# A change to a kernel

A Trainium2 kernel in raw Bass. Each change is traced through the code before it is run; then its result is given, and at the end why.

## The inputs

From the reference program:

~~~python
kernel_name = 'mk_prb_d1_jaxref_r4_186c12'
_drawn_inputs = setup_inputs
def setup_inputs(seed: int=0):
    np.random.seed(seed)
    _w = jnp.asarray
    def _L0_attn_setup():
        import jax, jax.numpy as jnp
        import numpy as np
        B, N, DIM, H = (2, 512, 256, 16)
        DH = DIM // H
        SCALE = DH ** (-0.5)
        def _rotary_emb(n, d, dtype):
            inv_freq = 1.0 / 10000.0 ** (jnp.arange(0, d, 2, dtype=jnp.float32) / d)
            freqs = jnp.outer(jnp.arange(n, dtype=jnp.float32), inv_freq)
            return jnp.concatenate([freqs, freqs], axis=-1).astype(dtype)
        def _rotate_half(x):
            x1, x2 = jnp.split(x, 2, axis=-1)
            return jnp.concatenate([-x2, x1], axis=-1)
        def _apply_rotary(freqs, t):
            return t * jnp.cos(freqs) + _rotate_half(t) * jnp.sin(freqs)
        key = jax.random.key(seed)
        ks = jax.random.split(key, 4)
        x = jax.random.normal(ks[0], (B, N, DIM), dtype=jnp.float32)
        Wq = jax.random.normal(ks[1], (DIM, DIM), dtype=jnp.float32) * DIM ** (-0.5)
        Wkv = jax.random.normal(ks[2], (DIM, DIM), dtype=jnp.float32) * DIM ** (-0.5)
        Wout = jax.random.normal(ks[3], (DIM, DIM), dtype=jnp.float32) * DIM ** (-0.5)
        bout = jnp.zeros((DIM,), dtype=jnp.float32)
        return {'x': x, 'Wq': Wq, 'Wkv': Wkv, 'Wout': Wout, 'bout': bout}
    _L0_attn_in = _L0_attn_setup()
    def _L0_ffn_setup():
        import jax, jax.numpy as jnp
        import numpy as np
        DIM = 256
        HIDDEN = 768
        SCALE = 1.0 / 127.0
        def _dequant(w_int, dtype):
            return w_int.astype(dtype) * jnp.asarray(SCALE, dtype)
        key = jax.random.key(seed)
        k_x, k_g, k_u, k_d = jax.random.split(key, 4)
        x = jax.random.normal(k_x, (4, 512, DIM), dtype=jnp.float32)
        w_gate = jax.random.randint(k_g, (HIDDEN, DIM), -127, 128, dtype=jnp.int32)
        w_up = jax.random.randint(k_u, (HIDDEN, DIM), -127, 128, dtype=jnp.int32)
        w_down = jax.random.randint(k_d, (DIM, HIDDEN), -127, 128, dtype=jnp.int32)
        return {'x': x, 'w_gate': w_gate, 'w_up': w_up, 'w_down': w_down}
    _L0_ffn_in = _L0_ffn_setup()
    _d = {'L0_attn_x': _L0_attn_in['x'], 'L0_attn_Wq': _L0_attn_in['Wq'], 'L0_attn_Wkv': _L0_attn_in['Wkv'], 'L0_attn_Wout': _L0_attn_in['Wout'], 'L0_attn_bout': _L0_attn_in['bout'], 'L0_ffn_w_gate': _L0_ffn_in['w_gate'], 'L0_ffn_w_up': _L0_ffn_in['w_up'], 'L0_ffn_w_down': _L0_ffn_in['w_down']}
    _x0 = _d['L0_attn_x']
    _d['L0_attn_x'] = jax.random.normal(jax.random.fold_in(jax.random.key(seed), 1), (4, 1024, 256), dtype=_x0.dtype)
    del _x0
    return _d
def setup_inputs(seed=0):
    import zlib
    import numpy as np
    out = dict(_drawn_inputs(seed))
    spreads = {'L0_attn_bout': (0.0, 0.8)}
    factors = {'L0_attn_Wq': 8.0, 'L0_attn_Wkv': 8.0, 'L0_attn_Wout': 8.0}
    for name, (base, spread) in spreads.items():
        noise = np.random.default_rng([zlib.crc32(name.encode()), seed]).standard_normal(out[name].shape)
        drawn = base * np.exp(spread * noise) if base else spread * noise
        out[name] = jnp.asarray(drawn.astype(out[name].dtype))
    for name, factor in factors.items():
        out[name] = (out[name] * factor).astype(out[name].dtype)
    return out
~~~

## The kernel

This version passes the check below. Parts that the changes do not touch are left out, as marked.

~~~python
from contextlib import ExitStack
import numpy as np
import concourse.bass as bass
from concourse import mybir
ALU = mybir.AluOpType
ACT = mybir.ActivationFunctionType
AX = mybir.AxisListType
F32 = mybir.dt.float32
BF16 = mybir.dt.bfloat16
FP16 = mybir.dt.float16
I32 = mybir.dt.int32
P = 128
BATCH, SEQ, DIM = 4, 1024, 256
HEADS, DH = 16, 16
# ... lines 15 to 18 left out
CHUNK = 512
CT = CHUNK // P
CPB = SEQ // CHUNK
BT = SEQ // P
NCHUNK = BATCH * CPB
KD = DIM // P
KH = HIDDEN // P
HG = HEADS * DH // P
HPG = P // DH
PAIRS = BATCH * HEADS // 2
PPB = HEADS // 2
RING = 4
STEPS = BT
NPART = 2
PROD = 3 * DH
MPARTS = 3
ROWS = PROD + MPARTS
HEAD_ROWS = 64
M_UNIT = (2.0 ** 15, 2.0 ** 5, 1.0)
MAXES = 2 * BT
LEAD = 12
# ... lines 40 to 46 stand in the diff
LAG = 10
TILES_FROM = (LAG - FIRST_SLOT) // RING
LAST = FIRST_SLOT + TURNS * RING
CREDIT = 2
QH = SEQ // CHUNK
# ... lines 52 to 63 stand in the diff
FRONT_AT = {0: 2, 1: 3, 2: 4, 4: 5, 7: 6, 8: 7, 13: 0, 14: 1}
GATE_BANKS = (6, 0)
LEAD_BANK = 2
LEAD_FROM = CPB
UNITS = 2 * LEAD // (NCHUNK - LEAD_FROM)
def build(nc, x, w_q, w_kv, w_out, b_out, w_gate, w_up, w_down, rope, ident, out):
    xt = x.rearrange("b (t p) d -> b p t d", p=P)
    out_t = out.rearrange("b (t p) d -> b p t d", p=P)
    parts_d = nc.dram_tensor("parts_d", [2, BATCH * HEADS, NPART * DH, SEQ], FP16).ap()
    o_d = nc.dram_tensor("o_d", [BATCH, HG, P, SEQ], F32).ap()
    o_heads = o_d.rearrange("b g (h d) (q n) -> (b g h) d q n", d=DH, q=QH)
    inv_d = nc.dram_tensor("inv_d", [BATCH * HEADS, SEQ], F32).ap()
    inv_groups = inv_d.rearrange("(b g h) n -> b g h n", g=HG, h=HPG)
    with ExitStack() as ctx:
        def sb(name, shape, dt):
            return ctx.enter_context(nc.sbuf_tensor(name, shape, dt))
        def sem(name):
            return ctx.enter_context(nc.semaphore(name))
# ... lines 82 to 90 left out
        wqkv = sb("wqkv", [P, KD, 2 * DIM], F32)
        wo = sb("wo", [P, HG, DIM], F32)
        bias = sb("bias", [P, DIM], F32)
        wlast = sb("wlast", [P, DIM], F32)
        x_all = sb("x_all", [P, BATCH * BT, DIM], F32)
        v_all = sb("v_all", [P, BATCH * BT, DIM], F32)
# ... lines 97 to 104 left out
        side = sb("side", [P, 5 * CHUNK + 3 * KH * CHUNK // 2 + KD * HIDDEN], F32)
# ... lines 106 to 114 left out
        int_d = carve(KH * DIM, I32, "p (k n) -> p k n", k=KH)
        xn = carve(CT * DIM, F32, "p (t d) -> p t d", t=CT)
        xnT = carve(KD * CHUNK, F32, "p (k n) -> p k n", k=KD)
        xh = [carve(KD * CHUNK // 2, FP16, "p (k n) -> p k n", k=KD) for _ in range(2)]
        xl = [carve(KD * CHUNK // 2, FP16, "p (k n) -> p k n", k=KD) for _ in range(2)]
        rope_a = [carve(2 * DIM, F32) for _ in range(2)]
        rope_b = [carve(2 * DIM, F32) for _ in range(2)]
        qk = carve(CT * 2 * DIM, F32, "p (t n) -> p t n", t=CT)
        front_room = used[0]
        parts = [carve(NPART * CHUNK // 2, FP16, "p (s n) -> p s n", s=NPART) for _ in range(4)]
# ... lines 125 to 128 left out
        wd = carve(KH * DIM // 2, FP16, "p (k n) -> p k n", side, k=KH)
        gact = [carve(CHUNK, F32, None, side) for _ in range(2)]
        hid = [carve(CHUNK, F32, None, side) for _ in range(3)]
        hh = carve(KH * CHUNK // 2, FP16, "p (k n) -> p k n", side, k=KH)
        hl = carve(KH * CHUNK // 2, FP16, "p (k n) -> p k n", side, k=KH)
        assert used[0] <= side.shape[1]
        qs = [sb(f"qs{i}", [P, SEQ], FP16) for i in range(RING)]
        ks = [sb(f"ks{i}", [P, SEQ], FP16) for i in range(RING)]
        negmax = [sb(f"negmax{i}", [P, QH, 2, BT], F32) for i in range(2)]
# ... lines 138 to 144 left out
        probs = [carve(CHUNK, F32) for _ in range(PBUF * PER_STEP)]
        vstage = [carve(2 * BT * 2 * DH, F32, "p (a k n) -> p a k n", a=2, k=BT) for _ in range(2)]
        osb = [carve(CHUNK, F32) for _ in range(2)]
# ... lines 148 to 152 left out
        res = [carve(DIM, F32) for _ in range(2)]
        assert used[0] <= front_room
        used[0] = 0
        olast = [carve(HG * CHUNK, F32, "p (g n) -> p g n", side, g=HG) for _ in range(2)]
        ilast = [carve(HG * CHUNK, F32, "p (g n) -> p g n", side, g=HG) for _ in range(2)]
        rlast = carve(BT * DIM, F32, "p (t d) -> p t d", side, t=BT)
        recip = carve(CT * PER_STEP, F32, "p (c j) -> p c j", side, c=CT)
        onorm = carve(CHUNK, F32, None, side)
        assert used[0] <= side.shape[1]
        ps = ctx.enter_context(nc.psum_tensor("ps", [P, 8, CHUNK], F32))
# ... lines 163 to 208 left out
        max_scores = sem("max_scores")
        max_done = sem("max_done")
        rowmax_done = sem("rowmax_done")
        msplit = sem("msplit")
        msplit_done = sem("msplit_done")
        mturned = sem("mturned")
        mrows_done = sem("mrows_done")
        m_in = [sem(f"m_in{i}") for i in range(RING)]
        scores_done = sem("scores_done")
# ... lines 218 to 223 stand in the diff
        inv_stored = [sem(f"inv_stored{i}") for i in range(2)]
        tile_in = [sem(f"tile_in{i}") for i in range(2)]
        divided = sem("divided")
        wout_done = sem("wout_done")
        wout_copied = sem("wout_copied")
        late_done = sem("late_done")
        res_done = sem("res_done")
        res_free = [sem(f"res_free{i}") for i in range(2)]
        front_in = sem("front_in")
# ... lines 233 to 244 left out
        block = ctx.enter_context(nc.Block())
        def bank_proj(t):
            return ps[:, t, :]
        def bank_gate(j):
            return ps[:, GATE_BANKS[j % 2], :]
        def bank_up(j):
            return ps[:, GATE_BANKS[j % 2] + 1, :]
        def bank_x(k):
            return ps[:, 4 + k, :]
        def bank_turn(g):
            return ps[:, 4 + g, :]
        def bank_down(c, t):
            if c < NCHUNK - 1:
                return ps[:, 4 + t // 2, (t % 2) * DIM:(t % 2 + 1) * DIM]
            return ps[:, 4 + t, 0:DIM]
# ... lines 260 to 275 stand in the diff
                c = b * CPB + s
                for g in range(4):
                    sp.wait_ge(lo_done, 4 * c + g + 1)
                    for k in range(NPART):
                        dst = parts_d[g // HG, bass.ds((b * HG + g % HG) * HPG, HPG), k * DH:(k + 1) * DH,
                                      s * CHUNK:(s + 1) * CHUNK]
                        sp.dma_start(dst, parts[g][:, k, :]).then_inc(parts_stored[g], 16)
            def load_pair(p, ring):
# ... lines 284 to 286 left out
                for a in range(2):
                    top = HEAD_ROWS * a
                    q = parts_d[0, bass.ds(2 * p + a, 1), :, :].rearrange("o r n -> (o r) n")
                    k = parts_d[1, bass.ds(2 * p + a, 1), :, :].rearrange("o r n -> (o r) n")
                    for tile, first, part in ((qs, 0, q[0:DH, :]), (qs, DH, q), (ks, 0, k), (ks, 2 * DH, k[0:DH, :])):
                        n = part.shape[0]
                        sp.dma_start(tile[ring][top + first:top + first + n, :], part).then_inc(stacks_in[ring], 16)
            def load_mrows(p, slot):
                sp.wait_ge(mrows_done, p + 1)
                n = MPARTS * BT
                for a in range(2):
                    top = HEAD_ROWS * a + PROD
# ... lines 299 to 305 stand in the diff
                    half, a = j // 2, j % 2
                    sp.dma_start(o_heads[bass.ds(2 * p + a, 1), :, half, :].rearrange("o d n -> (o d) n"),
                                 osb[slot % 2][32 * j:32 * j + DH, :]).then_inc(o_stored[slot % 2], 16)
            def store_inv(p, slot):
                sp.wait_ge(inv_done, p + 1)
                for half in range(QH):
                    tok = slice(half * CHUNK, (half + 1) * CHUNK)
                    sp.dma_start(inv_d[bass.ds(2 * p, 2), tok], invs[slot % 2][half * HEAD_ROWS:(half + 1) * HEAD_ROWS, :]
# ... lines 314 to 322 left out
            def store_res(b, t, n, k):
                if isinstance(n, int) and n >= LOOP_TILES:
# ... lines 325 to 327 left out
                sp.dma_start(out_t[bass.ds(b, 1), :, bass.ds(t, 1), :].rearrange("o p t d -> p (o t d)"),
                             res[k]).then_inc(res_free[k], 16)
# ... lines 330 to 334 left out
            sp.dma_start(wqkv[:, :, 0:DIM], w_q.rearrange("(k p) n -> p k n", p=P)).then_inc(wqkv_in, 16)
            sp.dma_start(wqkv[:, :, DIM:], w_kv.rearrange("(k p) n -> p k n", p=P)).then_inc(wqkv_in, 16)
# ... lines 337 to 340 left out
            sp.dma_start(bias[:, :], b_out.rearrange("(o n) -> o n", o=1).to_broadcast((P, DIM))).then_inc(bias_in, 16)
# ... lines 342 to 348 left out
            for j in range(PER_STEP):
# ... lines 350 to 352 left out
            for i in range(RING):
                for a in range(2):
                    top = HEAD_ROWS * a + PROD
                    sp.dma_start(ks[i][top:top + MPARTS, :], unit_rows[:, :]).then_inc(units_in, 16)
# ... lines 357 to 364 left out
            def load_last(g, landed):
                rows = P if g == 0 else BACK_ROWS
                for k in range(CPB):
                    tok = slice(k * CHUNK, (k + 1) * CHUNK)
                    sp.dma_start(olast[k][0:rows, g, :], o_d[BATCH - 1, g, 0:rows, tok]).then_inc(landed, 16)
                    src = inv_groups[BATCH - 1, g, 0:rows // DH, tok]
                    sp.dma_start(ilast[k][0:rows, g, :], src.unsqueeze(1).to_broadcast((rows // DH, DH, CHUNK))
                                 ).then_inc(landed, 16)
            def slot(p, j, load, rows, tiles):
                for b, t, n, k in tiles:
                    sp.wait_ge(divided, CREDIT + n - 1)
                    if n is tiles[0][2]:
                        m = (j + 1) % 2
                        sp.wait_ge(inv_stored[m], 16 * QH * ((p - 3 - m) // 2 + 1))
                    load_tile(b, t, k)
                if p == PAIRS - 2:
                    sp.wait_ge(inv_stored[0], 16 * QH * (PAIRS - RING) // 2)
                    load_last(0, front_in)
                if load:
                    if not isinstance(p, int) or p >= 2:
                        sp.wait_ge(scores_done, QH * STEPS * (p - 1))
                    load_pair(p + 2, (j + 2) % RING)
                if not isinstance(p, int) or p >= 1:
                    store_o(p - 1, j - 1)
                if not isinstance(p, int) or p >= 1:
                    store_inv(p - 1, j - 1)
                for b, t, n, k in tiles:
                    store_res(b, t, n, k)
                if rows:
                    load_mrows(p + 1, j + 1)
            for p in range(FIRST_SLOT):
                slot(p, p, True, True, [])
            for i in range(TILES_FROM):
                for j in range(FIRST_SLOT, FIRST_SLOT + RING):
                    slot(i * RING + j, j, True, True, [])
            for i in range(TURNS - TILES_FROM):
                for j in range(RING):
                    tile = (i // 2, i % 2 * RING + j, i * RING + j, j % 2)
                    slot(i * RING + LAG + j, LAG + j, True, True, [tile])
            def tile_of(n):
                return n // BT, n % BT, n, n % 2
            p = PAIRS - 2
            slot(p, p, False, True, [tile_of(p - LAG)])
            p = PAIRS - 1
            sp.wait_ge(divided, CREDIT + p - LAG - 1)
            load_tile(*tile_of(p - LAG)[0:2], (p - LAG) % 2)
            sp.wait_ge(divided, CREDIT + p - LAG)
            load_tile(*tile_of(p - LAG + 1)[0:2], (p - LAG + 1) % 2)
            store_o(p - 1, p - 1)
            sp.wait_ge(divided, CREDIT + p - LAG + 1)
            load_tile(*tile_of(p - LAG + 2)[0:2], (p - LAG + 2) % 2)
            store_inv(p - 1, p - 1)
            store_res(*tile_of(p - LAG))
            for k in range(2):
                sp.wait_ge(inv_stored[k], 16 * QH * (PAIRS // 2 - k))
# ... lines 420 to 422 left out
            for k in range(4):
                two = slice(2 * k, 2 * k + 2)
# ... lines 425 to 429 left out
        @block.tensor
        def _(pe):
            def turn_x(c):
# ... lines 433 to 435 left out
                for k in range(KD):
                    for t in range(CT):
                        mm = pe.transpose(bank_x(k)[:, t * P:(t + 1) * P], xn[:, t, k * P:(k + 1) * P], identf[:, :])
                        if c + k + t == 0:
                            mm.then_inc(wout_done, CREDIT)
                    mm.then_inc(xT_ready, 1)
            def project(c):
                pe.wait_ge(xT_copied, 2 * KD * (c + 1))
                for t in range(CT):
# ... lines 445 to 449 left out
                    for k in range(KD):
                        mm = pe.matmul(bank_proj(t), xnT[:, k, t * P:(t + 1) * P], wqkv[:, k, :],
                                       start=(k == 0), stop=(k == KD - 1))
                    mm.then_inc(proj_done, 1)
            def gate_up(c, j):
# ... lines 455 to 461 left out
                elif j == 1:
# ... lines 463 to 466 left out
                for w, bank, done in ((wg, bank_gate(j), gate_done), (wu, bank_up(j), up_done)):
                    n = 0
                    for k in range(KD):
                        for xp in (xh[c % 2], xl[c % 2]):
                            mm = pe.matmul(bank, w[:, k, j * P:(j + 1) * P], xp[:, k, :],
                                           start=(n == 0), stop=(n == 2 * KD - 1))
                            n += 1
                    mm.then_inc(done, 1)
            def turn_qk(c):
# ... lines 476 to 478 left out
                else:
                    pe.wait_ge(mrows_done, 1)
                for g in range(4):
# ... lines 482 to 484 left out
                    for t in range(CT):
                        mm = pe.transpose(bank_turn(g)[:, t * P:(t + 1) * P], qk[:, t, g * P:(g + 1) * P], identf[:, :])
                    mm.then_inc(turned, 1)
            def down(c, t):
# ... lines 489 to 493 left out
                for n in range(2 * KH):
                    hp = (hh, hl)[n // KH]
                    mm = pe.matmul(bank_down(c, t), hp[:, n % KH, t * P:(t + 1) * P], wd[:, n % KH, :],
                                   start=(n == 0), stop=(n == 2 * KH - 1))
                mm.then_inc(down_done, 1)
# ... lines 499 to 514 left out
            def lead(n):
                pl, kt, h = n // MAXES, n % MAXES // 2, n % 2
                if n % MAXES == 0:
                    pe.wait_ge(stacks_in[pl], 16 * 8)
                pe.wait_ge(max_done, n)
                for a in range(2):
                    top = HEAD_ROWS * a
                    mm = pe.matmul(ps[:, LEAD_BANK + a, :], qs[pl][top:top + PROD, kt * P:(kt + 1) * P],
                                   ks[pl][top:top + PROD, h * CHUNK:(h + 1) * CHUNK], start=True, stop=True)
                mm.then_inc(max_scores, 1)
            def turn_max(p, slot_of, before, bank):
                pe.wait_ge(msplit_done, p + 1)
                pe.wait_ge(*before)
                pe.transpose(ps[:, bank, 0:P // 2].bitcast(FP16), mparts[slot_of % 2][:, :], identh[:, :]
                             ).then_inc(mturned, 1)
# ... lines 530 to 534 left out
            pe.matmul(ps[:, 7, 0:2], onesf[:, :], wmax[:, :], start=True, stop=True).then_inc(wsum_done, 1)
            for c in range(NCHUNK):
# ... lines 537 to 545 left out
                    turn_x(c + 1)
                else:
                    pe.wait_ge(identh_ready, 1)
                    turn_max(0, 0, (y_done, CT * c), 4)
                units = lead_units(c)
                for j in range(2, KH):
                    if units:
                        if j == 2:
                            pe.wait_ge(rope_read, CT * (c + 1))
# ... lines 555 to 561 stand in the diff
                if isinstance(turn, int) and turn + ls == 0:
# ... lines 563 to 588 stand in the diff
                last = part in (WHOLE, 1)
# ... lines 590 to 598 stand in the diff
                n = MAXES * p + k
                if k == 0:
                    pe.wait_ge(stacks_in[ring], 16 * 8 * (turn + pl // RING + 1))
                if not isinstance(n, int) or n >= 2:
                    pe.wait_ge(max_done, n - 1)
                for a in range(2):
                    top = HEAD_ROWS * a
                    mm = pe.matmul(ps[:, 2 * h + a, :], qs[ring][top:top + PROD, kt * P:(kt + 1) * P],
                                   ks[ring][top:top + PROD, h * CHUNK:(h + 1) * CHUNK], start=True, stop=True)
                mm.then_inc(max_scores, 1)
            def project_tile(n, k, bank):
                pe.wait_ge(divided, CREDIT + n + 1)
                for g in range(HG):
                    mm = pe.matmul(ps[:, bank, 0:DIM], atile[k][:, g, :], wo[:, g, :], start=(g == 0), stop=(g == HG - 1))
                mm.then_inc(wout_done, 1)
            def last_out(t):
                return ps[:, t // 2, (t % 2) * DIM:(t % 2 + 1) * DIM]
            def project_front(t):
                if t == 0:
                    pe.wait_ge(late_done, (BATCH - 1) * BT - LOOP_TILES)
                pe.matmul(last_out(t), olast[t // CT][:, 0, t % CT * P:(t % CT + 1) * P], wo[:, 0, :],
                          start=(t % 2 == 0), stop=False)
# ... lines 621 to 647 stand in the diff
                        if slot in LATE_AT:
                            n = LATE_AT[slot]
                            pe.wait_ge(late_done, n - LOOP_TILES)
# ... lines 651 to 660 stand in the diff
            for t in range(CT):
                down_rest(last, t)
            pe.wait_ge(units_in, 16 * 2 * RING)
            for ls in range(FIRST):
                step(0, ls)
# ... lines 666 to 684 stand in the diff
                               sum_rows, start=True, stop=True)
            mm.then_inc(sums_turned, 1)
            for t in range(2, CT):
                project_back(t)
            pe.wait_ge(inverted, 1)
            for c in range(CT):
                for j in range(PER_STEP):
                    mm = pe.matmul(ps[32 * j:32 * j + 32, 5, c * P:(c + 1) * P],
                                   recip[:, c, j:j + 1].to_broadcast((P, 32)), identf[:, :], start=True, stop=True)
            mm.then_inc(spread, 1)
            for t in range(CT, BT):
                project_back(t)
            pe.wait_ge(wlast_in, 16 * PER_STEP)
            pe.wait_ge(normed, 1)
            for t in range(BT):
                rows = slice(t // CT * HEAD_ROWS, (t // CT + 1) * HEAD_ROWS)
                mm = pe.matmul(last_out(t), onorm[rows, t % CT * P:(t % CT + 1) * P], wlast[rows, :],
                               start=False, stop=(t % 2 == 1))
                if t % 2:
                    mm.then_inc(last_done, 1)
        @block.scalar
        def _(act):
# ... lines 707 to 718 left out
            def copy_x(c, k):
# ... lines 720 to 723 left out
                act.activation(xnT[:, k, :], bank_x(k), ACT.Copy).then_inc(xT_copied, 1)
                act.activation(xh[c % 2][:, k, :], bank_x(k), ACT.Copy).then_inc(xT_copied, 1)
# ... lines 726 to 729 left out
            def high(c, j):
                if j == 0:
                    act.wait_ge(down_done, CT * c)
                act.wait_ge(hid_done, KH * c + j + 1)
                act.activation(hh[:, j, :], hid[j % 3][:, :], ACT.Copy).then_inc(hh_done, 1)
            def high_qk(c):
                if c == 0:
                    act.wait_ge(wud_ready, 2)
                for g in range(4):
# ... lines 739 to 745 stand in the diff
                n = MPARTS * MAXES
                act.activation(mrows[slot % 2][:, :], ps[0:n, bank, 0:P // 2].bitcast(FP16), ACT.Copy
                               ).then_inc(mrows_done, 1)
            roots(0, CT)
            normalise(0)
            roots(CT, 2 * CT)
            for k in range(KD):
                copy_x(0, k)
            act.wait_ge(ratio_done, 1)
            act.activation(scale[:, 0:1], ratio[:, 1:2], ACT.Sqrt, scale=4.0).then_inc(root_done, 1)
            for c in range(NCHUNK):
                more = c + 1 < NCHUNK
                if c:
                    high_qk(c - 1)
                if more:
# ... lines 761 to 764 left out
                if more:
                    copy_x(c + 1, 0)
                else:
                    rows(0, 0, 0, 4)
                high(c, 1)
                silu(c, 2)
                if more:
                    copy_x(c + 1, 1)
                for j in range(3, KH):
                    silu(c, j)
                    high(c, j - 1)
                high(c, KH - 1)
                if c < 2:
# ... lines 778 to 821 stand in the diff
            def moments(first, n):
                for t in range(first, first + n):
                    if t % CT == 0:
                        dve.wait_ge(x_in[t // CT], 16)
                    dve.bn_stats(stats[:, t, :], x_all[:, t, :]).then_inc(stats_done, 1)
                    if t > first:
                        dve.wait_ge(stats_done, t)
                        dve.bn_aggr(mv[:, t - 1, :], stats[:, t - 1, :]).then_inc(var_done, 1)
# ... lines 830 to 837 left out
            def rotate(c, t):
# ... lines 839 to 845 left out
                half = DH // 2
                dve.wait_ge(rope_done, CT * c + max(t - 1, 0))
                dve.tensor_tensor(a, src, cos, ALU.mult)
                dve.tensor_tensor(b[:, :, :, 0:half], src[:, :, :, half:DH], sin[:, :, :, 0:half], ALU.mult)
                dve.tensor_tensor(b[:, :, :, half:DH], src[:, :, :, 0:half], sin[:, :, :, half:DH], ALU.mult
# ... lines 851 to 887 left out
            def balance():
                for o in range(2):
                    dve.tensor_reduce(wmax[:, o:o + 1], wqkv[:, :, o * DIM:(o + 1) * DIM], AX.XY, ALU.max,
                                      apply_absolute_value=True).then_inc(wmax_done, 1)
                dve.wait_ge(wsum_done, 1)
                dve.tensor_scalar(wsum[:, :], ps[:, 7, 0:2], 1e-30, None, ALU.max).then_inc(wsum_done, 1)
# ... lines 894 to 905 left out
            def maxima(turn, m, h, bank):
                pl, kt = m // STEPS, m % STEPS
                k = 2 * kt + h
                p = turn * RING + pl
                n = MAXES * p + k
                dve.wait_ge(max_scores, n + 1)
                dve.tensor_reduce(negmax[pl % 2][:, h, :, kt], ps[:, bank:bank + 2, :],
                                  AX.X, ALU.max, negate=True).then_inc(max_done, 1)
                if k == 0 and not (isinstance(p, int) and p == 0):
                    combine(p - 1, pl - 1)
            def combine(p, pl):
                if not (isinstance(p, int) and p < 2):
                    dve.wait_ge(msplit_done, p - 1)
                dve.wait_ge(max_done, MAXES * (p + 1))
                dve.tensor_tensor(rowmax[pl % 2][:, :, :], negmax[pl % 2][:, 0, :, :], negmax[pl % 2][:, 1, :, :],
# ... lines 921 to 933 left out
            for c in range(NCHUNK):
# ... lines 935 to 943 left out
                for j in range(2, KH):
                    if units:
                        n = units[j - 2]
                        maxima(0, n // 2, n % 2, LEAD_BANK)
# ... lines 948 to 957 left out
            def invert(p, slot):
                dve.wait_ge(o_stored[slot % 2], 16 * (PER_STEP + 1) * pairs_before(p, slot))
                if not isinstance(p, int) or p >= 2:
                    dve.wait_ge(inv_stored[slot % 2], 16 * QH * (pairs_before(p, slot) - 1))
# ... lines 962 to 964 left out
            def step(turn, ls, last_turn=False):
                m = ls + LEAD
                q = ls // STEPS
                if not last_turn or m < RING * STEPS:
                    maxima(turn, m, 0, 0)
                    maxima(turn, m, 1, 2)
                if last_turn and m == RING * STEPS:
                    combine(PAIRS - 1, RING - 1)
                if ls % STEPS == INV_AT and (q or not isinstance(turn, int)) and not (last_turn and q == RING - 1):
                    invert(turn * RING + q - 1, q - 1)
            for ls in range(FIRST):
                step(0, ls)
            for i in range(TURNS):
                for ls in range(FIRST, FIRST + RING * STEPS):
                    step(i, ls)
            for ls in range(FIRST, RING * STEPS):
                step(TURNS, ls, True)
            def divide_last(g, landed, done):
                rows = P if g == 0 else BACK_ROWS
                dve.wait_ge(landed, 16 * 2 * CPB)
                for k in range(CPB):
                    dve.tensor_tensor(olast[k][0:rows, g, :], olast[k][0:rows, g, :], ilast[k][0:rows, g, :], ALU.mult
                                      ).then_inc(done, 1)
            def add_late(n):
                dve.wait_ge(wout_done, CREDIT + n + 1)
                dve.wait_ge(res_free[n % 2], 16 * (n // 2 + 1))
                dve.tensor_tensor(res[n % 2], ps[:, 0, 0:DIM], x_all[:, n, :], ALU.add).then_inc(late_done, 1)
            divide_last(0, front_in, front_divided)
            invert(PAIRS - 2, RING - 2)
# ... lines 994 to 997 left out
            dve.reciprocal(recip, ps[:, 4, 0:CT * PER_STEP].rearrange("p (c j) -> p c j", c=CT)).then_inc(inverted, 1)
            dve.wait_ge(spread, 1)
            dve.tensor_tensor(onorm, osb[(PAIRS - 1) % 2], ps[:, 5, :], ALU.mult).then_inc(normed, 1)
            for t in range(BT):
                dve.wait_ge(last_done, t // 2 + 1)
                dve.tensor_tensor(rlast[:, t, :], ps[:, t // 2, (t % 2) * DIM:(t % 2 + 1) * DIM],
                                  x_all[:, (BATCH - 1) * BT + t, :], ALU.add).then_inc(last_res, 1)
        @block.gpsimd
        def _(pool):
# ... lines 1007 to 1018 left out
            for w, of, i in ((wu, int_u, 1), (wd, int_d, 2)):
                pool.wait_ge(ints_in[i], 16)
                pool.tensor_copy(w[:, :, :], of).then_inc(wud_ready, 1)
# ... lines 1022 to 1027 left out
            def keep_values(c):
                pool.wait_ge(rope_done, CT * (c + 1))
                pool.tensor_copy(v_all[:, c * CT:(c + 1) * CT, :], qk[:, :, DIM:2 * DIM]).then_inc(v_kept, 1)
# ... lines 1031 to 1035 left out
            def split_max(p, slot):
                pool.wait_ge(rowmax_done, p + 1)
                if not (isinstance(p, int) and p < 2):
# ... lines 1039 to 1060 left out
            def stage_values(p, batch, slot, pair):
                for a in range(2):
                    src = v_all[:, bass.ds(batch * BT, BT), bass.ds(pair * 2 * DH + a * DH, DH)]
# ... lines 1064 to 1076 left out
            def add_tile(n, k, row):
                pool.wait_ge(wout_copied, n + 1)
                pool.tensor_tensor(res[k], res[k], x_all[:, bass.ds(row, 1), :].rearrange("p o d -> p (o d)"), ALU.add
                                   ).then_inc(res_done, 1)
            def slot(turn, j, tiles):
                for tile in tiles:
                    divide(*tile)
                for tile in tiles:
                    if not isinstance(tile[0], int) or tile[0] < LOOP_TILES:
                        add_tile(*tile, tile[0])
                q = j + 1
                p = turn * RING + q
                if isinstance(p, int) and p >= PAIRS:
                    return
                split_max(p, q)
                pool.wait_ge(pv_done, STEPS * (p - 1))
                stage_values(p, p // PPB, q, p % PPB)
            for j in range(FIRST_SLOT):
                slot(0, j, [])
            for i in range(TILES_FROM):
                for j in range(FIRST_SLOT, FIRST_SLOT + RING):
                    slot(i, j, [])
            for i in range(TURNS - TILES_FROM):
                for j in range(RING):
                    slot(i + TILES_FROM, FIRST_SLOT + j, [(i * RING + j, j % 2)])
            for j in range(FIRST_SLOT, RING):
                n = LAST - LAG + j - FIRST_SLOT
                slot(TURNS, j, [(n, n % 2)])
# ... lines 1105 to 1113 left out
    both = np.stack([cos, sin], 1)[:, :, None, :] * scale[None, None, :, None]
    both = both.reshape(BT, P, 2, 2, DH).transpose(1, 0, 2, 3, 4)
    return np.ascontiguousarray(both.astype(np.float32))
def kernel(L0_attn_x, L0_attn_Wq, L0_attn_Wkv, L0_attn_Wout, L0_attn_bout,
# ... lines 1118 to 1138 left out
    args.append(nc.dram_tensor("out_dram", (BATCH, SEQ, DIM), F32, kind="ExternalOutput").ap())
# ... lines 1140 to 1142 left out
~~~

## The check

Each version is built for the chip and then run in the instruction-level simulator with its race detector on. The run must end, and the outputs must be finite and agree with the reference within bounds. A version can fail by a data race, a semaphore race, a deadlock, NaN or inf, wrong values, a read of memory that it has not written, or a refusal by the build. The simulator fills memory that was never written with NaN and refuses most reads of bytes that still belong to an earlier tile. The race detector takes semaphore waits and drains, with what follows from them, as order. Queue order serves between TensorE's matmuls and transposes, except in the row-tile case below; on another engine it does not order a compute instruction's write after an earlier compute instruction's read, whatever the distance. It also counts as data races, when nothing orders them, two engines on one PSUM bank and 32-partition quadrant, reads included; two matmuls from different row tiles of one tiling mode into one bank and quadrant; and two Pool instructions in which different Q7 cores both read or both write the same 16 partitions, the cores being counted from each operand's start partition. A wait on an engine's compute instruction covers its earlier compute instructions. Most reads of SBUF or PSUM bytes last written under another tensor's name are refused, padding included.

## Change 1, to the kernel above

~~~diff
--- before.py
+++ after.py
@@ -40,7 +40,7 @@
 T_AT = 6
 INV_AT = 4
 COPY_O_AT = 1
-TILE_SLOT = 3
+TILE_SLOT = 2 * T_AT
 FIRST_SLOT = 2
 FIRST = FIRST_SLOT * STEPS + 1
 TURNS = PAIRS // RING - 1
@@ -52,12 +52,10 @@
 PER_STEP = 2 * QH
 PBUF = 4
 TURN_INDEX = PER_STEP * T_AT + 2
-PER_PAIR = PER_STEP * STEPS + 1
+TILE_INDEX = TURN_INDEX + 1
 WHOLE = None
-TILE_VALUES = {5: (0, WHOLE), 6: (1, 0), 7: (1, 1), 8: (2, 0), 9: (2, 1), 10: (3, 0), 11: (3, 1), 12: (4, WHOLE),
-               13: (5, 0), 14: (5, 1), 15: (6, 0), 16: (6, 1), 17: (7, 0), 18: (7, 1)}
-PLAIN_VALUES = {4: (0, 0), 5: (0, 1), 6: (1, 0), 7: (1, 1), 8: (2, 0), 9: (2, 1), 10: (3, 0), 11: (3, 1),
-                12: (4, 0), 13: (4, 1), 14: (5, WHOLE), 15: (6, 0), 16: (6, 1), 17: (7, 0), 18: (7, 1)}
+VALUES = {PBUF + n: divmod(n, 2) for n in range(2 * STEPS)}
+LAST_VALUES = {n: VALUES[n] for n in range(PBUF, 14)} | {14: (5, WHOLE), 15: (6, WHOLE), 16: (7, WHOLE)}
 LOOP_TILES = PAIRS - LAG
 BACK_ROWS = P - 2 * DH
 LATE_AT = {6: 22, 11: 23}
@@ -218,6 +216,7 @@
         exp_done = sem("exp_done")
         v_staged = sem("v_staged")
         pv_done = sem("pv_done")
+        pv_front = sem("pv_front")
         o_copied = sem("o_copied")
         o_stored = [sem(f"o_stored{i}") for i in range(2)]
         inv_done = sem("inv_done")
@@ -260,16 +259,21 @@
         def lead_units(c):
             n = max(c - LEAD_FROM, 0) * UNITS
             return range(n, n + UNITS) if c >= LEAD_FROM else range(0)
-        def ring_index(ls, j):
-            kt = ls % STEPS
+        def with_tile(p):
+            return p >= LAG
+        def pair_base(p):
+            return (PER_STEP * STEPS + 1) * p + max(p - LAG, 0)
+        def place(p, kt, j):
             n = PER_STEP * kt + j
-            return n + (n >= TURN_INDEX)
-        def score_bank(ls, j):
-            return 4 + ring_index(ls, j) % 3
-        turn_bank = 4 + TURN_INDEX % 3
-        def loop_tile(i, ls):
-            j = (ls - 1) // STEPS - FIRST_SLOT
-            return i * RING + j, j % 2
+            if n < TURN_INDEX:
+                return pair_base(p) + n
+            return pair_base(p) + n + (p + 1 < PAIRS) + with_tile(p)
+        def turn_place(p):
+            return pair_base(p) + TURN_INDEX
+        def tile_place(p):
+            return pair_base(p) + TURN_INDEX + (p + 1 < PAIRS)
+        def score_bank(n):
+            return 4 + n % 3
         @block.sync
         def _(sp):
             def store_chunk(b, s):
@@ -299,7 +303,7 @@
                     sp.dma_start(qs[slot % RING][top:top + MPARTS, :], mrows[slot % 2][a * n:(a + 1) * n, :]
                                  ).then_inc(m_in[slot % RING], 16)
             def store_o(p, slot):
-                sp.wait_ge(o_copied, p + 1)
+                sp.wait_ge(o_copied, QH * (p + 1))
                 sp.dma_start(sums[slot % 2], osb[slot % 2][DH:DH + 32 * (PER_STEP - 1) + 1:32, :]
                              ).then_inc(o_stored[slot % 2], 16)
                 for j in range(PER_STEP):
@@ -555,7 +559,21 @@
                         lead(units[j - 2])
                     gate_up(c, j)
                 turn_qk(c)
-            def scores(turn, ls, half, turned_here=True):
+            def free(p, n):
+                if n < 0:
+                    return
+                if n < pair_base(p):
+                    p -= 1
+                if p + 1 < PAIRS and n == turn_place(p):
+                    pe.wait_ge(mrows_done, p + 2)
+                elif with_tile(p) and n == tile_place(p):
+                    pe.wait_ge(wout_copied, p - LAG + 1)
+                else:
+                    n -= pair_base(p)
+                    if n > TURN_INDEX:
+                        n -= (p + 1 < PAIRS) + with_tile(p)
+                    pe.wait_ge(exp_done, PER_STEP * STEPS * p + n + 1)
+            def scores(turn, ls, half):
                 p = turn * RING + ls // STEPS
                 ring = (ls // STEPS) % RING
                 kt = ls % STEPS
@@ -563,26 +581,20 @@
                     pe.wait_ge(y_done, CT * (NCHUNK - 1) + 2 + half)
                 if kt == 0 and half == 0:
                     pe.wait_ge(m_in[ring], 32 * (turn + ls // (RING * STEPS) + 1))
-                last = ring_index(ls, 2 * half + 1) - 3
-                if turned_here and TURN_INDEX in (last - 1, last):
-                    pe.wait_ge(mrows_done, p + 2)
-                tiles = last + 1 - (last >= TURN_INDEX)
-                if not isinstance(turn, int) or turn or ls // STEPS or tiles > 0:
-                    pe.wait_ge(exp_done, PER_STEP * STEPS * p + tiles)
+                for a in range(2):
+                    free(p, place(p, kt, 2 * half + a) - 3)
                 for a in range(2):
                     top = HEAD_ROWS * a
-                    mm = pe.matmul(ps[:, score_bank(ls, 2 * half + a), :], ks[ring][top:top + ROWS, kt * P:(kt + 1) * P],
+                    mm = pe.matmul(ps[:, score_bank(place(p, kt, 2 * half + a)), :], ks[ring][top:top + ROWS, kt * P:(kt + 1) * P],
                                    qs[ring][top:top + ROWS, half * CHUNK:(half + 1) * CHUNK], start=True, stop=True)
                 mm.then_inc(scores_done, 1)
-            def values(p, pl, kt, part, tile=None):
+            def values(p, pl, kt, part):
                 if kt == 0:
                     pe.wait_ge(v_staged, p + 1)
                     if p:
-                        pe.wait_ge(o_copied, p)
+                        pe.wait_ge(o_copied, QH * (p - 1) + part + 1)
                     else:
                         pe.wait_ge(y_done, CT * NCHUNK)
-                    if tile:
-                        pe.wait_ge(wout_copied, tile[0] + 1)
                 if part in (WHOLE, 0):
                     pe.wait_ge(exp_done, PER_STEP * (STEPS * p + kt + 1))
                 cols = slice(0, CHUNK) if part is WHOLE else slice(part * CHUNK // 2, (part + 1) * CHUNK // 2)
@@ -590,9 +602,11 @@
                 for j in range(PER_STEP):
                     mm = pe.matmul(ps[32 * j:32 * j + 32, 7, cols], vstage[pl % 2][:, j % 2, kt, :],
                                    probs[PER_STEP * (kt % PBUF) + j][:, cols], start=(kt == 0 and part in (WHOLE, 0)),
-                                   stop=(kt == STEPS - 1 and last))
+                                   stop=(kt == STEPS - 1))
                 if last:
                     mm.then_inc(pv_done, 1)
+                elif kt == STEPS - 1:
+                    mm.then_inc(pv_front, 1)
             def maxima(turn, m, h):
                 pl, kt = m // STEPS, m % STEPS
                 p, ring, k = turn * RING + pl, pl % RING, 2 * kt + h
@@ -621,27 +635,20 @@
             def project_back(t):
                 pe.matmul(last_out(t), olast[t // CT][0:BACK_ROWS, 1, t % CT * P:(t % CT + 1) * P], wo[0:BACK_ROWS, 1, :],
                           start=False, stop=False)
-            def step(turn, ls, last_turn=False, tile=None):
+            def step(turn, ls, last_turn=False):
                 pl = ls // STEPS
                 p = turn * RING + pl
                 m = ls + LEAD
                 more = not last_turn or m < RING * STEPS
                 for half in range(2):
                     slot = 2 * (ls % STEPS) + half
-                    scores(turn, ls, half, not last_turn or pl + 1 < RING)
-                    block = (TILE_VALUES if tile else PLAIN_VALUES).get(slot)
-                    of, pair = p, pl
-                    if block is None and not (isinstance(p, int) and p == 0):
-                        block, of, pair = PLAIN_VALUES.get(slot + 2 * STEPS), p - 1, pl - 1
-                    long = (tile and slot == TILE_SLOT) or (block and block[1] is WHOLE)
-                    if more and long:
-                        maxima(turn, m, half)
-                    if tile and slot == TILE_SLOT:
-                        pe.wait_ge(o_copied, p)
-                        project_tile(*tile, 7)
+                    scores(turn, ls, half)
+                    block, of, pair = (LAST_VALUES if p + 1 == PAIRS else VALUES).get(slot), p, pl
+                    if block is None and p:
+                        block, of, pair = VALUES.get(slot + 2 * STEPS), p - 1, pl - 1
                     if block:
-                        values(of, pair, *block, tile)
-                    if last_turn and pl + 1 == RING:
+                        values(of, pair, *block)
+                    if p + 1 == PAIRS:
                         if slot == 0:
                             pe.wait_ge(max_done, MAXES * PAIRS)
                             pe.wait_ge(front_divided, CPB)
@@ -651,10 +658,13 @@
                             project_tile(n, n % 2, 0)
                         if slot in FRONT_AT:
                             project_front(FRONT_AT[slot])
-                    if slot == 2 * T_AT and (not last_turn or pl + 1 < RING):
-                        turn_max(p + 1, pl + 1, (exp_done, PER_STEP * (STEPS * p + T_AT)), turn_bank)
-                    if more and not long:
+                    if slot == 2 * T_AT and p + 1 < PAIRS:
+                        turn_max(p + 1, pl + 1, (exp_done, PER_STEP * (STEPS * p + T_AT)), score_bank(turn_place(p)))
+                    if more:
                         maxima(turn, m, half)
+                    if slot == TILE_SLOT and with_tile(p):
+                        free(p, tile_place(p) - 3)
+                        project_tile(p - LAG, (p - LAG) % 2, score_bank(tile_place(p)))
             last = NCHUNK - 1
             for t in range(CT):
                 down_most(last, t)
@@ -666,19 +676,17 @@
             for i in range(TILES_FROM):
                 for ls in range(FIRST, FIRST + RING * STEPS):
                     step(i, ls)
-            for i in range(TURNS - TILES_FROM):
+            for i in range(TILES_FROM, TURNS):
                 for ls in range(FIRST, FIRST + RING * STEPS):
-                    step(i + TILES_FROM, ls, tile=loop_tile(i, ls))
+                    step(i, ls)
             for ls in range(FIRST, RING * STEPS):
-                n = LAST - LAG + ls // STEPS - FIRST_SLOT
-                step(TURNS, ls, True, (n, n % 2))
-            for slot in range(2 * STEPS, 2 * STEPS + 3):
-                values(PAIRS - 1, RING - 1, *PLAIN_VALUES[slot])
+                step(TURNS, ls, True)
+            values(PAIRS - 1, RING - 1, *LAST_VALUES[2 * STEPS])
             pe.wait_ge(back_divided, CPB)
             for t in range(2):
                 project_back(t)
             pe.wait_ge(exp_done, PER_STEP * PAIRS * STEPS)
-            pe.wait_ge(o_copied, PAIRS)
+            pe.wait_ge(o_copied, QH * PAIRS)
             sum_rows = identf.rearrange("p (j r) -> p j r", j=PER_STEP)[:, :, DH]
             for c in range(CT):
                 mm = pe.matmul(ps[:, 4, c * PER_STEP:(c + 1) * PER_STEP], osb[(PAIRS - 1) % 2][:, c * P:(c + 1) * P],
@@ -739,7 +747,7 @@
                     act.wait_ge(turned, 4 * c + g + 1)
                     act.wait_ge(parts_stored[g], 16 * NPART * c)
                     act.activation(parts[g][:, 0, :], bank_turn(g), ACT.Copy).then_inc(hi_done, 1)
-            def rows(p, slot, turn, bank=turn_bank):
+            def rows(p, slot, turn, bank):
                 act.wait_ge(mturned, p + 1)
                 if not (isinstance(p, int) and p < 2):
                     act.wait_ge(m_in[(slot - 2) % RING], 32 * (turn + (slot - 2) // RING + 1))
@@ -778,44 +786,50 @@
                     roots(2 * CT + 3 * CT * c, 2 * CT + 3 * CT * (c + 1))
             high_qk(NCHUNK - 1)
             act.activation(warm[:, :], epsb[:, :], ACT.Exp)
-            def exps(turn, ls, tile=None, last_turn=False):
-                p = turn * RING + ls // STEPS
+            def exps(turn, ls):
+                pl = ls // STEPS
+                p = turn * RING + pl
                 kt = ls % STEPS
                 s = turn * RING * STEPS + ls
                 for j in range(PER_STEP):
-                    if j == 0 and not (isinstance(s, int) and s < PBUF):
+                    if j == 0 and s >= PBUF:
                         act.wait_ge(pv_done, s - PBUF + 1)
                     if j % 2 == 0:
                         act.wait_ge(scores_done, QH * s + j // 2 + 1)
-                    act.activation(probs[PER_STEP * (kt % PBUF) + j], ps[:, score_bank(ls, j), :], ACT.Exp
+                    act.activation(probs[PER_STEP * (kt % PBUF) + j], ps[:, score_bank(place(p, kt, j)), :], ACT.Exp
                                    ).then_inc(exp_done, 1)
-                    if j == 0 and kt == COPY_O_AT and not (isinstance(p, int) and p == 0):
-                        copy_o(p - 1, ls // STEPS - 1, turn)
-                    if j == 1 and kt == T_AT and (not last_turn or ls // STEPS + 1 < RING):
-                        rows(p + 1, ls // STEPS + 1, turn)
-                    if tile and j == 0 and kt == (TILE_SLOT + 1) // 2:
-                        copy_tile(*tile)
-            def copy_o(p, slot, turn):
-                act.wait_ge(pv_done, STEPS * (p + 1))
-                if not (isinstance(p, int) and p < 2):
-                    act.wait_ge(o_stored[slot % 2], 16 * (PER_STEP + 1) * (turn * (RING // 2) + slot // 2))
-                act.activation(osb[slot % 2], ps[:, 7, :], ACT.Copy).then_inc(o_copied, 1)
-            def copy_tile(n, k):
+                    if j % 2 and kt == COPY_O_AT and p:
+                        copy_o(p - 1, pl - 1, turn, j // 2)
+                    if j == 1 and kt == T_AT:
+                        if p + 1 < PAIRS:
+                            rows(p + 1, pl + 1, turn, score_bank(turn_place(p)))
+                        if with_tile(p):
+                            copy_tile(p - LAG, (p - LAG) % 2, score_bank(tile_place(p)))
+            def copy_o(p, slot, turn, half):
+                if half == 0:
+                    if p + 1 < PAIRS:
+                        act.wait_ge(pv_front, p + 1)
+                    else:
+                        act.wait_ge(pv_done, STEPS * (p + 1))
+                    if p >= 2:
+                        act.wait_ge(o_stored[slot % 2], 16 * (PER_STEP + 1) * (turn * (RING // 2) + slot // 2))
+                else:
+                    act.wait_ge(pv_done, STEPS * (p + 1))
+                cols = slice(half * CHUNK // 2, (half + 1) * CHUNK // 2)
+                act.activation(osb[slot % 2][:, cols], ps[:, 7, cols], ACT.Copy).then_inc(o_copied, 1)
+            def copy_tile(n, k, bank):
                 act.wait_ge(wout_done, CREDIT + n + 1)
                 act.wait_ge(res_free[k], 16 * ((n - k) // 2 + 1))
-                act.activation(res[k], ps[:, 7, 0:DIM], ACT.Copy).then_inc(wout_copied, 1)
+                act.activation(res[k], ps[:, bank, 0:DIM], ACT.Copy).then_inc(wout_copied, 1)
             for ls in range(FIRST):
                 exps(0, ls)
-            for i in range(TILES_FROM):
+            for i in range(TURNS):
                 for ls in range(FIRST, FIRST + RING * STEPS):
                     exps(i, ls)
-            for i in range(TURNS - TILES_FROM):
-                for ls in range(FIRST, FIRST + RING * STEPS):
-                    exps(i + TILES_FROM, ls, loop_tile(i, ls))
             for ls in range(FIRST, RING * STEPS):
-                n = LAST - LAG + ls // STEPS - FIRST_SLOT
-                exps(TURNS, ls, (n, n % 2), True)
-            copy_o(PAIRS - 1, RING - 1, TURNS)
+                exps(TURNS, ls)
+            for half in range(QH):
+                copy_o(PAIRS - 1, RING - 1, TURNS, half)
         @block.vector
         def _(dve):
             dve.memset(epsb[:, :], EPS).then_inc(var_done, 1)
~~~

### Trace

1. The hunks in diff order.
 - `TILE_SLOT` goes from 3 to 12.
 - `PER_PAIR` and the two value tables become `TILE_INDEX`, `VALUES` and `LAST_VALUES`.
 - New semaphore `pv_front`.
 - `ring_index` and the old `score_bank` become `pair_base`, `place`, `turn_place`, `tile_place` and `score_bank(n)`, over banks 4 to 6.
 - `store_o` waits on `QH * (p + 1)`.
 - New `free`; `scores` calls it for the ring waits.
 - `values` waits for half an output copy and increments `pv_front` on the front half of the last key tile.
 - `step` uses one table for all pairs but the last; the projection of a tile moves from bank 7 to a ring place.
 - The PE loops, the tail values and the final `o_copied` wait follow.
 - `rows` takes its bank; `exps` calls `copy_o` twice per pair; `copy_o` copies half of bank 7 at a time; `copy_tile` reads the ring bank.

2. Constants: PER_STEP = 4, PBUF = 4, STEPS = 8, PAIRS = 32, LAG = 10, TURN_INDEX = 26. `VALUES = {4 + n: divmod(n, 2)}` for n = 0..15 maps slot 4 to (0,0), slot 5 to (0,1), slot 17 to (6,1), slot 18 to (7,0) and slot 19 to (7,1). Slots 16 to 19 spill into slots 0 to 3 of the next pair through `VALUES.get(slot + 2 * STEPS)`. All sixteen blocks of a pair occur once.

3. Does the ring numbering agree between engines? For p = 0, place is n below 26 and n + 1 from there on; the pair takes 33 places and `pair_base(1)` = 33. For p = 10 the base is 330, the turn sits at 356, the tile at 357 and n = 26 at 358; the pair takes 34 places and `pair_base(11)` = 363 + 1 = 364. Pair 31 has a tile and no turn: tile at offset 26, n = 26 at offset 27, which is consistent. PE and ACT call the same functions, so the banks match.

4. Does `free` name the occupant three places back? For p = 1, kt = 0, j = 0, place 33 gives 30. It is below the base, so p becomes 0; 30 > 26 subtracts 1 to give 29, and the wait is `exp_done >= 30`. Place 30 belongs to n = 29. Right. For p = 10, slot 13: places 358 and 359 give 355 (exp n = 25) and 356, the turn, waiting `mrows_done >= 12`. Slot 14 gives 357, the tile, waiting `wout_copied >= 1`, and 358. Right again.

5. Can the turn or the tile deadlock? At slot 12, PE runs `turn_max` after `exp_done >= 32p + 24`, which frees offset 23. Then maxima, then `free(p, tile_place(p) - 3)`, offset 24, `exp_done >= 32p + 25`, then `project_tile`. ACT after exp n = 25 runs `rows` and `copy_tile`; both producers are issued in slot 12, before slot 13 needs `mrows_done`. ACT's exp n = 24 needs only the scores of slot 12, issued first. No cycle appears on these two engines.

6. Does the probs ring hang? `act.wait_ge(pv_done, s - PBUF + 1)` at kt = 4 wants pv_done 8p + 1, from (0,1) at slot 5, which lies before slot 8. At kt = 2 of the next pair it wants 8p + 7, i.e. block (6,1) at slot 1. Satisfied. Slot 4's scores need exps up to n = 6, which precede `copy_o` half 1. No cycle.

7. Now bank 7. Which order holds between the copy of half 0 and the last values block? ACT for pair p + 1, kt = 1, after exp j = 1 calls `copy_o(p, ..., 0)`. With p + 1 < PAIRS it does only `act.wait_ge(pv_front, p + 1)` (and `o_stored` for p >= 2), then `act.activation(osb[slot % 2][:, cols], ps[:, 7, cols], ACT.Copy)` with cols 0:256 on all 128 partitions.

8. `pv_front` is incremented by block (7,0), issued on PE in slot 2 of pair p + 1. In slot 3 PE issues scores, then block (7,1): `pe.matmul(ps[32 * j:32 * j + 32, 7, cols], ...)` with cols 256:512 for j = 0..3, hence all four quadrants of bank 7.

9. Does anything hold block (7,1) until ACT finished half 0? In `values`, kt = 7, so the `o_copied` wait under `if kt == 0` is skipped; part = 1, so the `exp_done` wait is skipped as well. The scores of slot 3 come first: n = 6, 7 give offsets 3 and 4, so `exp_done >= 32(p+1) + 5`, the exp n = 4 (kt = 1, j = 0). The half-0 copy follows exp n = 5, so that wait does not cover it. The maxima of slot 2 wait on `max_done`, a Vector count that trails no copy of this pair's output.

10. Does ACT instead wait for block (7,1)? Its wait for `pv_done >= STEPS * (p + 1)` appears for half 0 only when p + 1 == PAIRS. The exp wait at kt = 1 is pv_done 8p + 6, below the 8p + 8 given by (7,1). So neither direction is ordered: PE writes bank 7 columns 256:512 while ACT reads columns 0:256 of the same bank and the same quadrants. The Trainium skill's PSUM page says that disjoint columns of one bank and quadrant still collide and that different engines must be kept apart by bank × quadrant. That is met first with p = 0, in pair 1.

11. A second case: block (0,0) of pair p + 1 at slot 4 waits `o_copied >= QH * p + 1`, i.e. only half 0 copied. Its scores wait for offsets 5 and 6, up to exp n = 6. ACT's half-1 copy follows exp n = 7. So PE writes columns 0:256 while ACT may read 256:512 of bank 7. Same conflict, every pair.

12. Values otherwise: `start` on (0,0) clears the has_written bits of the whole bank, and (0,1) without start then overwrites its half; (7,1) of the old pair is issued earlier on PE, so the sums are not broken. The old data of half 1 survive the clearing, since only bits are cleared. No wrong values arise from that.

13. The tail: `LAST_VALUES` gives (4,1) at slot 13, whole blocks 5, 6 at 14, 15 and 7 after the loop. The last copy waits for `pv_done` 256, so it is clean. `store_o` at `QH * (p + 1)` and the final `o_copied >= 64` match two increments a pair.

14. Weighing: ring places, counts and progress hold by hand. The unordered sharing of bank 7 between ScalarE's half copies and TensorE's other half needs no special schedule to count, since no wait links the two, and it occurs from pair 1 on. The forecast is that the race detector will report a PSUM bank conflict on bank 7.

Verdict before the run: it fails with a data race (chance of passing: 4 in 100).

### Result

The version failed with a data race.

~~~text
PsumBankConflict: PSUM bank conflict (core 0): PE WRITE(ps) and the earlier Activation READ(ps) both use PSUM bank 7, partitions 0-31, and nothing orders them: the earlier instruction is Activation instruction #239 and engine PE is only synchronized with Activation instructions through #237.
Prior Instruction I-9127 : ACT Activation wait:S[pv_front]>=1 out=[dt.float32@arena_set+9216:[[15360, 128], [1, 256]]] in=[dt.float32@ps_set+3584:[[4096, 128], [1, 256]], 0, 1, 0] func=ActivationFunctionType.Copy  update:S[o_copied]++1
Current Instruction I-2571 :  PE Matmult out=[dt.float32@ps_set+3840:[[4096, 32], [1, 256]]] in=[dt.float32@arena_set+6400:[[15360, 128], [1, 256]], dt.float32@arena_set+8416:[[15360, 128], [1, 32]]] start_tensor_calc=False stop_tensor_calc=True tile_size=(128, 32) tile_position=(0, 0) 
~~~

## Why change 1 failed

Another version passed the same check. Against the failing version (the hunks that bear on the fault; 5 others are left out):

~~~diff
--- before.py
+++ after.py
@@ -216,7 +216,6 @@
         exp_done = sem("exp_done")
         v_staged = sem("v_staged")
         pv_done = sem("pv_done")
-        pv_front = sem("pv_front")
         o_copied = sem("o_copied")
         o_stored = [sem(f"o_stored{i}") for i in range(2)]
         inv_done = sem("inv_done")
@@ -303,7 +300,7 @@
                     sp.dma_start(qs[slot % RING][top:top + MPARTS, :], mrows[slot % 2][a * n:(a + 1) * n, :]
                                  ).then_inc(m_in[slot % RING], 16)
             def store_o(p, slot):
-                sp.wait_ge(o_copied, QH * (p + 1))
+                sp.wait_ge(o_copied, p + 1)
                 sp.dma_start(sums[slot % 2], osb[slot % 2][DH:DH + 32 * (PER_STEP - 1) + 1:32, :]
                              ).then_inc(o_stored[slot % 2], 16)
                 for j in range(PER_STEP):
@@ -592,7 +589,7 @@
                 if kt == 0:
                     pe.wait_ge(v_staged, p + 1)
                     if p:
-                        pe.wait_ge(o_copied, QH * (p - 1) + part + 1)
+                        pe.wait_ge(o_copied, p)
                     else:
                         pe.wait_ge(y_done, CT * NCHUNK)
                 if part in (WHOLE, 0):
@@ -602,11 +599,9 @@
                 for j in range(PER_STEP):
                     mm = pe.matmul(ps[32 * j:32 * j + 32, 7, cols], vstage[pl % 2][:, j % 2, kt, :],
                                    probs[PER_STEP * (kt % PBUF) + j][:, cols], start=(kt == 0 and part in (WHOLE, 0)),
-                                   stop=(kt == STEPS - 1))
+                                   stop=(kt == STEPS - 1 and last))
                 if last:
                     mm.then_inc(pv_done, 1)
-                elif kt == STEPS - 1:
-                    mm.then_inc(pv_front, 1)
             def maxima(turn, m, h):
                 pl, kt = m // STEPS, m % STEPS
                 p, ring, k = turn * RING + pl, pl % RING, 2 * kt + h
@@ -686,7 +681,7 @@
             for t in range(2):
                 project_back(t)
             pe.wait_ge(exp_done, PER_STEP * PAIRS * STEPS)
-            pe.wait_ge(o_copied, QH * PAIRS)
+            pe.wait_ge(o_copied, PAIRS)
             sum_rows = identf.rearrange("p (j r) -> p j r", j=PER_STEP)[:, :, DH]
             for c in range(CT):
                 mm = pe.matmul(ps[:, 4, c * PER_STEP:(c + 1) * PER_STEP], osb[(PAIRS - 1) % 2][:, c * P:(c + 1) * P],
@@ -798,25 +793,17 @@
                         act.wait_ge(scores_done, QH * s + j // 2 + 1)
                     act.activation(probs[PER_STEP * (kt % PBUF) + j], ps[:, score_bank(place(p, kt, j)), :], ACT.Exp
                                    ).then_inc(exp_done, 1)
-                    if j % 2 and kt == COPY_O_AT and p:
-                        copy_o(p - 1, pl - 1, turn, j // 2)
-                    if j == 1 and kt == T_AT:
-                        if p + 1 < PAIRS:
-                            rows(p + 1, pl + 1, turn, score_bank(turn_place(p)))
-                        if with_tile(p):
-                            copy_tile(p - LAG, (p - LAG) % 2, score_bank(tile_place(p)))
-            def copy_o(p, slot, turn, half):
-                if half == 0:
-                    if p + 1 < PAIRS:
-                        act.wait_ge(pv_front, p + 1)
-                    else:
-                        act.wait_ge(pv_done, STEPS * (p + 1))
-                    if p >= 2:
-                        act.wait_ge(o_stored[slot % 2], 16 * (PER_STEP + 1) * (turn * (RING // 2) + slot // 2))
-                else:
-                    act.wait_ge(pv_done, STEPS * (p + 1))
-                cols = slice(half * CHUNK // 2, (half + 1) * CHUNK // 2)
-                act.activation(osb[slot % 2][:, cols], ps[:, 7, cols], ACT.Copy).then_inc(o_copied, 1)
+                    if j == 2 and kt == COPY_O_AT and p:
+                        copy_o(p - 1, pl - 1, turn)
+                    if j + 1 == PER_STEP and kt == COPY_O_AT and with_tile(p):
+                        copy_tile(p - LAG, (p - LAG) % 2, score_bank(tile_place(p)))
+                    if j == 1 and kt == T_AT and p + 1 < PAIRS:
+                        rows(p + 1, pl + 1, turn, score_bank(turn_place(p)))
+            def copy_o(p, slot, turn):
+                act.wait_ge(pv_done, STEPS * (p + 1))
+                if p >= 2:
+                    act.wait_ge(o_stored[slot % 2], 16 * (PER_STEP + 1) * (turn * (RING // 2) + slot // 2))
+                act.activation(osb[slot % 2], ps[:, 7, :], ACT.Copy).then_inc(o_copied, 1)
             def copy_tile(n, k, bank):
                 act.wait_ge(wout_done, CREDIT + n + 1)
                 act.wait_ge(res_free[k], 16 * ((n - k) // 2 + 1))
@@ -828,8 +815,7 @@
                     exps(i, ls)
             for ls in range(FIRST, RING * STEPS):
                 exps(TURNS, ls)
-            for half in range(QH):
-                copy_o(PAIRS - 1, RING - 1, TURNS, half)
+            copy_o(PAIRS - 1, RING - 1, TURNS)
         @block.vector
         def _(dve):
             dve.memset(epsb[:, :], EPS).then_inc(var_done, 1)
~~~

The cause is `copy_o` treating the two column halves of bank 7 as independent. In pair 1, at `kt == COPY_O_AT`, ScalarE waits only for `act.wait_ge(pv_front, p + 1)` and reads columns 0:256. `pv_front` is raised by block (7,0) in slot 2. In slot 3 PE issues block (7,1) into columns 256:512, all quadrants.

The message fits: the read starts at 3584 and the write at 3840, 256 elements on in the same bank, with `stop_tensor_calc=True`, which marks kt = 7. PE's last wait comes from slot 3's scores: n = 6, 7 free offsets 3, 4, so `exp_done` covers exp n = 4. Exp n = 5 and then the copy follow. That matches Activation #237 covered and #239 the copy.

The repair copies all of bank 7 once, after `act.wait_ge(pv_done, STEPS * (p + 1))`, drops `pv_front`, and makes the next pair's first block wait `pe.wait_ge(o_copied, p)`. Both directions are then ordered, a real cure. The kernel before change 1 had the same two waits.

The deciding rule stands in the check's text and in the Trainium skill's PSUM page: two engines on one bank and quadrant conflict, even at disjoint columns. That page reports a hardware error and wrong reads, so a chip is exposed whenever the two overlap in time (not run).

The trace in hindsight. The forecast was right, by the right cause: steps 7 to 10 decided it, and step 9's exp n = 4 matches #237.

Step 5 is false in "ACT's exp n = 24 needs only the scores of slot 12": with j = 0 at kt = 6 it also waits `pv_done` for 8p + 3, given by block (2,1) at slot 9. That comes earlier, so this wait makes no cycle. Step 5 also left out Pool, so step 14's claim that progress holds is not shown. `turn_max(p + 1, ...)` first waits `msplit_done >= p + 2`. The line that raises it is not printed; if it stands in Pool's `split_max(p + 1)`, that call comes after `add_tile`, which waits `wout_copied`, thus on `copy_tile` and on `project_tile`, which PE issues after `turn_max`. That would be a deadlock from pair 10, later than the reported fault; the passing version copies the tile at `kt == COPY_O_AT`, before the turn.

Step 11 names a second conflict, block (0,0) against the half-1 copy. It left out the `v_staged` wait, whose Pool lines are partly left out; the printed Pool wait, `STEPS * (p - 1)`, does not follow that copy. The message does not show this conflict; the passing version does not have it, since `o_copied` now counts whole copies. The passing run also uses the three-bank ring, though with the tile moved.

To carry over. When a PSUM evacuation is split by columns so that matmuls can go on in the other half, check order by bank and quadrant: each half's copy needs a wait against the writer of the other half too.
